# A change to a kernel

A Trainium2 kernel in Tile for eight cores. Each change is traced through the code before it is run; then its result is given, and at the end why.

## The inputs

From the reference program:

~~~python
kernel_name = 'mk_macaron_d1_jaxref_r8_fc5962'
_drawn_inputs = setup_float32
def setup_float32(seed: int=0):
    np.random.seed(seed)
    _w = jnp.asarray
    def _L0_attn_setup():
        import jax, jax.numpy as jnp
        import numpy as np
        B, S, D, H = (2, 256, 128, 16)
        HD = D // H
        MAX_BIAS = 8.0
        def _alibi_bias(T, Sk, dtype):
            slopes = (2.0 ** (-MAX_BIAS / H)) ** jnp.arange(1, H + 1, dtype=dtype)
            qpos = jnp.arange(T)[:, None]
            kpos = jnp.arange(Sk)[None, :]
            rel = -jnp.abs(kpos - qpos).astype(dtype)
            return slopes[:, None, None] * rel[None]
        key = jax.random.key(0)
        ks = jax.random.split(key, 5)
        sc = 1.0 / np.sqrt(D)
        return {'x': jax.random.normal(ks[0], (B, S, D), jnp.float32), 'Wq': jax.random.normal(ks[1], (D, D), jnp.float32) * sc, 'bq': jnp.zeros((D,), jnp.float32), 'Wk': jax.random.normal(ks[2], (D, D), jnp.float32) * sc, 'bk': jnp.zeros((D,), jnp.float32), 'Wv': jax.random.normal(ks[3], (D, D), jnp.float32) * sc, 'bv': jnp.zeros((D,), jnp.float32), 'Wo': jax.random.normal(ks[4], (D, D), jnp.float32) * sc, 'bo': jnp.zeros((D,), jnp.float32)}
    _L0_attn_in = _L0_attn_setup()
    def _L0_ffn_setup():
        import jax, jax.numpy as jnp
        import numpy as np
        B, T, D, E, TOP_K = (4, 512, 128, 8, 2)
        CAPACITY_FACTOR = 1.5
        key = jax.random.key(0)
        k1, k2, k3 = jax.random.split(key, 3)
        x = jax.random.normal(k1, (B, T, D), dtype=jnp.float32)
        Wr = jax.random.normal(k2, (E, D), dtype=jnp.float32) * 0.02
        We = jax.random.normal(k3, (E, D, D), dtype=jnp.float32) * 0.02
        return {'x': x, 'Wr': Wr, 'We': We}
    _L0_ffn_in = _L0_ffn_setup()
    _d = {'L0_attn_x': _L0_attn_in['x'], 'L0_attn_Wq': _L0_attn_in['Wq'], 'L0_attn_bq': _L0_attn_in['bq'], 'L0_attn_Wk': _L0_attn_in['Wk'], 'L0_attn_bk': _L0_attn_in['bk'], 'L0_attn_Wv': _L0_attn_in['Wv'], 'L0_attn_bv': _L0_attn_in['bv'], 'L0_attn_Wo': _L0_attn_in['Wo'], 'L0_attn_bo': _L0_attn_in['bo'], 'L0_ffn_Wr': _L0_ffn_in['Wr'], 'L0_ffn_We': _L0_ffn_in['We']}
    _x0 = _d['L0_attn_x']
    _d['L0_attn_x'] = jax.random.normal(jax.random.fold_in(jax.random.key(0), 1), (16, 512, 128), dtype=_x0.dtype)
    del _x0
    return _d
def setup_float32(seed=0):
    import zlib
    import numpy as np
    out = dict(_drawn_inputs(seed))
    spreads = {'L0_attn_bq': (0.0, 0.333),
     'L0_attn_bk': (0.0, 0.8),
     'L0_attn_bv': (0.0, 0.1),
     'L0_attn_bo': (0.0, 0.1)}
    factors = {}
    for name, (base, spread) in spreads.items():
        noise = np.random.default_rng([zlib.crc32(name.encode()), seed]).standard_normal(out[name].shape)
        drawn = base * np.exp(spread * noise) if base else spread * noise
        out[name] = jnp.asarray(drawn.astype(out[name].dtype))
    for name, factor in factors.items():
        out[name] = (out[name] * factor).astype(out[name].dtype)
    return out
def setup_inputs():
    return {k: jnp.asarray(v).astype(jnp.bfloat16) for k, v in setup_float32(0).items()}
~~~

## The kernel

This version passes the check below.

~~~python
import ml_dtypes
import numpy as np
import concourse.bass as bass
from concourse import mybir
F32 = mybir.dt.float32
BF16 = mybir.dt.bfloat16
ALU = mybir.AluOpType
ACTF = mybir.ActivationFunctionType
P = 128
NT = 4
NB = 2
E = 8
H = 16
HD = 8
CAP = 193.0
EPS = 1e-5
def input_shard_spec():
    return {"L0_attn_x": (("core_a", "core_b", "hbm"), None, None)}
def _consts():
    ident = np.eye(P, dtype=np.float32)
    tri = np.triu(np.ones((P, P), np.float32), 1)
    ones = np.ones((P, P), np.float32)
    cb = np.concatenate([ident, tri, ones], axis=1).astype(ml_dtypes.bfloat16)
    slopes = (2.0 ** (-8.0 / H)) ** np.arange(1, H + 1, dtype=np.float64)
    kl = np.arange(P, dtype=np.float64)[:, None, None]
    dl = np.arange(NT, dtype=np.float64)[None, :, None]
    w = np.exp(slopes[None, None, :] * (kl - 64 - 128 * dl))
    w[w < 1.2e-38] = 0.0
    winv = np.exp(-slopes[None, :] * (np.arange(P, dtype=np.float64)[:, None] - 64))
    qmask = (np.arange(P)[:, None] % 32 // HD == np.arange(4)[None, :])
    cf = np.concatenate([w.reshape(P, NT * H), winv, qmask], axis=1).astype(np.float32)
    return cb, cf
def bcast(ap, dim, n):
    shape = list(ap.shape)
    ap = ap.unsqueeze(dim)
    return ap.to_broadcast(shape[:dim] + [n] + shape[dim:])
def kernel(tc, ins, outs):
    nc = tc.nc
    x_in = ins["L0_attn_x"]
    out = outs[0]
    cb_np, cf_np = _consts()
    cb_d = nc.inline_tensor(cb_np, name="cb_d")
    cf_d = nc.inline_tensor(cf_np, name="cf_d")
    with (
        tc.sbuf_pool(name="const", bufs=1) as cp,
        tc.sbuf_pool(name="keep", bufs=1) as kp,
        tc.sbuf_pool(name="work", bufs=3) as wk,
        tc.sbuf_pool(name="pt", bufs=6) as ptp,
        tc.psum_pool(name="ps_s", bufs=2) as ps_s,
        tc.psum_pool(name="ps_av", bufs=1) as ps_av,
        tc.psum_pool(name="ps_m", bufs=3) as ps_m,
    ):
        x_sb = [kp.tile([P, NB, P], BF16, name=f"x{i}") for i in range(NT)]
        xv = x_in[:, :, :].rearrange("b (i p) d -> i p b d", p=P)
        cb = cp.tile([P, 3 * P], BF16, name="cb")
        cf = cp.tile([P, NT * H + H + 4], F32, name="cf")
        wr = cp.tile([P, E], BF16, name="wr")
        we = cp.tile([P, E, P], BF16, name="we")
        wq = cp.tile([P, P], BF16, name="wq")
        wk_ = cp.tile([P, P], BF16, name="wk_")
        wv = cp.tile([P, P], BF16, name="wv")
        wo = cp.tile([P, P], BF16, name="wo")
        bq = cp.tile([P, 1], BF16, name="bq")
        bv = cp.tile([P, 1], BF16, name="bv")
        bo = cp.tile([P, P], BF16, name="bo")
        nc.sync.dma_start(x_sb[0][:], xv[0])
        nc.scalar.dma_start(cb[:], cb_d[:, :])
        nc.gpsimd.dma_start(we[:], ins["L0_ffn_We"][:, :, :].rearrange("e d f -> d e f"))
        nc.sync.dma_start(wr[:], ins["L0_ffn_Wr"][:, :].rearrange("e d -> d e"))
        nc.scalar.dma_start(cf[:], cf_d[:, :])
        nc.sync.dma_start(x_sb[1][:], xv[1])
        nc.sync.dma_start(wq[:], ins["L0_attn_Wq"][:, :])
        nc.scalar.dma_start(wk_[:], ins["L0_attn_Wk"][:, :])
        nc.sync.dma_start(wv[:], ins["L0_attn_Wv"][:, :])
        nc.sync.dma_start(bq[:], ins["L0_attn_bq"][:].unsqueeze(1))
        nc.sync.dma_start(x_sb[2][:], xv[2])
        nc.sync.dma_start(x_sb[3][:], xv[3])
        nc.sync.dma_start(wo[:], ins["L0_attn_Wo"][:, :])
        nc.sync.dma_start(bv[:], ins["L0_attn_bv"][:].unsqueeze(1))
        nc.sync.dma_start(bo[:], ins["L0_attn_bo"][:].unsqueeze(0).to_broadcast([P, P]))
        ident = cb[:, 0:P]
        tri = cb[:, P : 2 * P]
        ones = cb[:, 2 * P : 3 * P]
        wtab = cf[:, 0 : NT * H].rearrange("p (t h) -> p t h", h=H)
        winv = cf[:, NT * H : NT * H + H]
        qmask = cf[:, NT * H + H :]
        mhalf = cp.tile([P, NB], F32, name="mhalf")
        nc.gpsimd.memset(mhalf[:], -0.5)
        bqf = cp.tile([P, 1], F32, name="bqf")
        nc.gpsimd.tensor_copy(bqf[:], bq[:])
        bvb = cp.tile([P, P], BF16, name="bvb")
        nc.gpsimd.tensor_copy(bvb[:], bv[:].to_broadcast([P, P]))
        vp = [
            [kp.tile([P, NT - j, H, 10], BF16, name=f"vp{b}_{j}") for j in range(NT)]
            for b in range(NB)
        ]
        for j in range(NT):
            for b in range(NB):
                nc.gpsimd.memset(vp[b][j][:, :, :, 9:10], 1.0)
                nc.gpsimd.tensor_copy(
                    vp[b][j][:, :, :, 8:9], wtab[:, 0 : NT - j, :].unsqueeze(3)
                )
        bo_bc = cp.tile([P, P], F32, name="bo_bc")
        kt = [kp.tile([P, NB, P], BF16, name=f"kt{i}") for i in range(NT)]
        qm = [[kp.tile([P, 4, P], BF16, name=f"qm{b}_{i}") for i in range(NT)] for b in range(NB)]
        x1b = [kp.tile([P, NB, P], F32, name=f"x1b{i}") for i in range(NT)]
        x2 = [kp.tile([P, NB, P], F32, name=f"x2_{i}") for i in range(NT)]
        mine = kp.tile([P, NT, NB, P], BF16, name="mine")
        sels = {}
        def layernorm_T(xin, tagp):
            st = wk.tile([P, NB, 6], F32, name="st")
            mv = wk.tile([P, NB, 2], F32, name="mv")
            for b in range(NB):
                nc.vector.bn_stats(st[:, b, :], xin[:, b, :])
            for b in range(NB):
                nc.vector.bn_aggr(mv[:, b, :], st[:, b, :])
            rs = wk.tile([P, NB], F32, name="rs")
            nc.gpsimd.tensor_scalar(rs[:], mv[:, :, 1], EPS, None, ALU.add)
            nc.gpsimd.tensor_tensor(rs[:], rs[:], mhalf[:], ALU.pow)
            xn = wk.tile([P, NB, P], BF16, name="xn")
            for b in range(NB):
                nc.vector.tensor_scalar(
                    xn[:, b, :], xin[:, b, :], mv[:, b, 0:1], rs[:, b : b + 1],
                    ALU.subtract, ALU.mult,
                )
            tp = ps_m.tile([P, NB, P], BF16, name="tp", tag="m")
            for b in range(NB):
                nc.tensor.transpose(tp[:, b, :], xn[:, b, :], ident)
            xt = wk.tile([P, NB, P], BF16, name="xt" + tagp)
            nc.vector.tensor_copy(xt[:], tp[:])
            return xt
        def moe(key, i, xin, xout):
            xt = layernorm_T(xin, "m")
            lg = ps_m.tile([P, NB, E], F32, name="lg", tag="m")
            for b in range(NB):
                nc.tensor.matmul(lg[:, b, :], xt[:, b, :], wr[:], start=True, stop=True)
            m8 = wk.tile([P, NB, 8], F32, name="m8")
            for b in range(NB):
                nc.vector.max(m8[:, b, :], lg[:, b, :])
            sel = kp.tile([P, NB, E], BF16, name=f"sel{key}{i}")
            sels[key, i] = sel
            nc.vector.tensor_tensor(
                sel[:], lg[:], m8[:, :, 1:2].to_broadcast([P, NB, E]), ALU.is_ge
            )
            dl = wk.tile([P, NB, E], F32, name="dl")
            nc.vector.tensor_tensor(
                dl[:], lg[:], m8[:, :, 0:1].to_broadcast([P, NB, E]), ALU.subtract
            )
            pos = ps_m.tile([P, NB, E], F32, name="pos", tag="m")
            for j in range(i + 1):
                nc.tensor.matmul(
                    pos[:], tri if j == i else ones, sels[key, j][:],
                    start=(j == 0), stop=(j == i),
                )
            ex = wk.tile([P, NB, E], F32, name="ex")
            nc.scalar.activation(ex[:], dl[:], ACTF.Exp)
            es = wk.tile([P, NB, E], F32, name="es")
            nc.vector.tensor_tensor(es[:], ex[:], sel[:], ALU.mult)
            den = wk.tile([P, NB], F32, name="den")
            nc.vector.tensor_reduce(den[:], es[:], axis=mybir.AxisListType.X, op=ALU.add)
            rd = wk.tile([P, NB], F32, name="rd")
            nc.vector.reciprocal(rd[:], den[:])
            gk = wk.tile([P, NB, E], F32, name="gk")
            nc.vector.scalar_tensor_tensor(gk[:], pos[:], CAP, es[:], ALU.is_lt, ALU.mult)
            g = wk.tile([P, NB, E], F32, name="g")
            nc.vector.scalar_tensor_tensor(
                g[:], gk[:], 0.5, rd[:].unsqueeze(2).to_broadcast([P, NB, E]),
                ALU.mult, ALU.mult,
            )
            yg = wk.tile([P, E, NB, P], BF16, name="yg")
            for b in range(NB):
                for hf in range(2):
                    y = ps_m.tile([P, 4, P], F32, name="y", tag="m")
                    nc.tensor.matmul(
                        y[:], xt[:, b, :], we[:, 4 * hf : 4 * hf + 4, :], start=True, stop=True
                    )
                    nc.vector.tensor_tensor(
                        yg[:, 4 * hf : 4 * hf + 4, b, :], y[:],
                        g[:, b, 4 * hf : 4 * hf + 4].unsqueeze(2).to_broadcast([P, 4, P]),
                        ALU.mult,
                    )
            mo = ps_m.tile([P, NB, P], F32, name="mo", tag="m")
            for e in range(E):
                nc.tensor.matmul(
                    mo[:], ident, yg[:, e, :, :], start=(e == 0), stop=(e == E - 1)
                )
            nc.vector.tensor_tensor(xout, xin[:], mo[:], ALU.add)
        def qkv(i, x1):
            xt = layernorm_T(x1, "a")
            nc.gpsimd.tensor_tensor(
                x1b[i][:], x1[:], bo_bc[:].unsqueeze(1).to_broadcast([P, NB, P]), ALU.add
            )
            qk = ps_m.tile([P, 2, NB, P], F32, name="qk", tag="m")
            nc.tensor.matmul(qk[:, 0], wq[:], xt[:], start=True, stop=True)
            nc.tensor.matmul(qk[:, 1], wk_[:], xt[:], start=True, stop=True)
            nc.vector.tensor_copy(kt[i][:], qk[:, 1])
            for b in range(NB):
                nc.vector.scalar_tensor_tensor(
                    qm[b][i][:], qk[:, 0, b, :].unsqueeze(1).to_broadcast([P, 4, P]),
                    bqf[:], qmask.unsqueeze(2).to_broadcast([P, 4, P]), ALU.add, ALU.mult,
                )
            v = ps_m.tile([P, NB, P], F32, name="v", tag="m")
            for b in range(NB):
                nc.tensor.matmul(v[:, b, :], xt[:, b, :], wv[:], start=True, stop=True)
            for b in range(NB):
                nd = NT - i
                vb = v[:, b, :].rearrange("p (h d) -> p h d", d=HD)
                nc.vector.tensor_tensor(
                    vp[b][i][:, :, :, 0:8],
                    vb.unsqueeze(1).to_broadcast([P, nd, H, HD]),
                    wtab[:, 0:nd, :].unsqueeze(3).to_broadcast([P, nd, H, HD]),
                    ALU.mult,
                )
        def attn(i, b):
            av = ps_av.tile([P, H, 10], F32, name="av")
            n = 0
            for j in range(i + 1):
                for hf in range(2):
                    s = ps_s.tile([P, 2, 4, P], F32, name="s")
                    for g2 in range(2):
                        r = 32 * (2 * hf + g2)
                        nc.tensor.matmul(
                            s[:, g2], kt[j][r : r + 32, b, :], qm[b][i][r : r + 32, :, :],
                            start=True, stop=True,
                        )
                    pt = ptp.tile([P, 8, P], BF16, name="pt")
                    nc.scalar.activation(
                        pt[:], s[:].rearrange("p a c q -> p (a c) q"), ACTF.Exp,
                        scale=float(HD) ** -0.5,
                    )
                    if j == i:
                        nc.gpsimd.affine_select(
                            out=pt[:], in_=pt[:], pattern=[[0, 8], [1, P]],
                            compare_op=ALU.is_ge, fill=0.0, base=0, channel_multiplier=-1,
                        )
                    for hh in range(8):
                        h = 8 * hf + hh
                        nc.tensor.matmul(
                            av[:, h, :], pt[:, hh, :], vp[b][j][:, i - j, h, :],
                            start=(n == 0), stop=(n == 16 * (i + 1) - 1),
                            skip_group_check=True,
                        )
                        n += 1
            rc = wk.tile([P, H], F32, name="rc")
            nc.vector.reciprocal(rc[:], av[:, :, 8])
            o = wk.tile([P, H, HD], BF16, name="o")
            nc.vector.tensor_tensor(
                o[:], av[:, :, 0:8], rc[:].unsqueeze(2).to_broadcast([P, H, HD]), ALU.mult
            )
            ot_ps = ps_m.tile([P, P], BF16, name="ot_ps", tag="m")
            nc.tensor.transpose(ot_ps[:], o[:].rearrange("p h d -> p (h d)"), ident)
            ot = wk.tile([P, P], BF16, name="ot")
            nc.vector.tensor_copy(ot[:], ot_ps[:])
            wo_ps = ps_m.tile([P, P], F32, name="wo_ps", tag="m")
            nc.tensor.matmul(wo_ps[:], ot[:], wo[:], start=True, stop=True)
            nc.vector.tensor_tensor(x2[i][:, b, :], x1b[i][:, b, :], wo_ps[:], ALU.add)
        x1 = [kp.tile([P, NB, P], F32, name=f"x1_{i}") for i in range(NT)]
        moe("a", 0, x_sb[0], x1[0][:])
        bop = ps_m.tile([P, P], F32, name="bop", tag="m")
        nc.tensor.matmul(bop[:], bvb[:], wo[:], start=True, stop=True)
        nc.vector.tensor_tensor(bo_bc[:], bop[:], bo[:], ALU.add)
        qkv(0, x1[0])
        for i in range(NT):
            for b in range(NB):
                attn(i, b)
            if i + 1 < NT:
                moe("a", i + 1, x_sb[i + 1], x1[i + 1][:])
                qkv(i + 1, x1[i + 1])
            moe("b", i, x2[i], mine[:, i])
        every = kp.tile([P, 8, NT * NB * P], BF16, name="every")
        with tc.collective(
            replica_groups=[list(range(8))], shared_outs=[every[:]], sems=1
        ) as cc:
            (recv,) = cc.sems
            cc.remote_dma_broadcast_einops(
                every[:], mine[:].rearrange("p i b d -> p (i b d)"),
                remote_sem=recv, repeat="R p f -> S p R f",
            )
            cc.wait_inc(recv, 16, acquire=[every[:]])
        ov = out[:, :, :].rearrange("(r b) (i p) d -> r p i b d", b=NB, p=P)
        engs = [nc.sync, nc.scalar]
        for r in range(8):
            ev = every[:, r, :].rearrange("p (i b d) -> p i b d", b=NB, d=P)
            for b in range(NB):
                engs[(r + b) % 2].dma_start(out=ov[r, :, :, b], in_=ev[:, :, b])
~~~

## The check

Each version is built for the chip and then run in the instruction-level simulator with its race detector on. The run must end, and the outputs must be finite and agree with the reference within bounds. A version can fail by a data race, a semaphore race, a deadlock, NaN or inf, wrong values, a read of memory that it has not written, or a refusal by the build. The simulator fills memory that was never written with NaN and refuses most reads of bytes that still belong to an earlier tile. Tile gives a tile its slot at its first write; tiles of one tag take their slots in the order in which the code first writes them, while other ready work may be reordered; a deadlock over slots is found when the kernel is built. The race detector takes semaphore waits and drains, with what follows from them, as order. Queue order serves between TensorE's matmuls and transposes, except in the row-tile case below; on another engine it does not order a compute instruction's write after an earlier compute instruction's read, whatever the distance. It also counts as data races, when nothing orders them, two engines on one PSUM bank and 32-partition quadrant, reads included; two matmuls from different row tiles of one tiling mode into one bank and quadrant; and two Pool instructions in which different Q7 cores both read or both write the same 16 partitions, the cores being counted from each operand's start partition. A wait on an engine's compute instruction covers its earlier compute instructions. Most reads of SBUF or PSUM bytes last written under another tensor's name are refused, padding included.

## Change 1, to the kernel above

~~~diff
--- before.py
+++ after.py
@@ -87,9 +87,7 @@
         mhalf = cp.tile([P, NB], F32, name="mhalf")
         nc.gpsimd.memset(mhalf[:], -0.5)
         bqf = cp.tile([P, 1], F32, name="bqf")
-        nc.gpsimd.tensor_copy(bqf[:], bq[:])
         bvb = cp.tile([P, P], BF16, name="bvb")
-        nc.gpsimd.tensor_copy(bvb[:], bv[:].to_broadcast([P, P]))
         vp = [
             [kp.tile([P, NT - j, H, 10], BF16, name=f"vp{b}_{j}") for j in range(NT)]
             for b in range(NB)
@@ -97,40 +95,47 @@
         for j in range(NT):
             for b in range(NB):
                 nc.gpsimd.memset(vp[b][j][:, :, :, 9:10], 1.0)
-                nc.gpsimd.tensor_copy(
-                    vp[b][j][:, :, :, 8:9], wtab[:, 0 : NT - j, :].unsqueeze(3)
-                )
         bo_bc = cp.tile([P, P], F32, name="bo_bc")
         kt = [kp.tile([P, NB, P], BF16, name=f"kt{i}") for i in range(NT)]
         qm = [[kp.tile([P, 4, P], BF16, name=f"qm{b}_{i}") for i in range(NT)] for b in range(NB)]
         x1b = [kp.tile([P, NB, P], F32, name=f"x1b{i}") for i in range(NT)]
-        x2 = [kp.tile([P, NB, P], F32, name=f"x2_{i}") for i in range(NT)]
+        x2 = [kp.tile([P, NB, P], BF16, name=f"x2_{i}") for i in range(NT)]
         mine = kp.tile([P, NT, NB, P], BF16, name="mine")
         sels = {}
-        def layernorm_T(xin, tagp):
+        def setup_late():
+            nc.gpsimd.tensor_copy(bvb[:], bv[:].to_broadcast([P, P]))
+            bop = ps_m.tile([P, P], F32, name="bop", tag="m")
+            nc.tensor.matmul(bop[:], bvb[:], wo[:], start=True, stop=True)
+            nc.vector.tensor_tensor(bo_bc[:], bop[:], bo[:], ALU.add)
+        def stats(xin):
             st = wk.tile([P, NB, 6], F32, name="st")
             mv = wk.tile([P, NB, 2], F32, name="mv")
             for b in range(NB):
                 nc.vector.bn_stats(st[:, b, :], xin[:, b, :])
-            for b in range(NB):
                 nc.vector.bn_aggr(mv[:, b, :], st[:, b, :])
+            ve = wk.tile([P, NB], F32, name="ve")
             rs = wk.tile([P, NB], F32, name="rs")
-            nc.gpsimd.tensor_scalar(rs[:], mv[:, :, 1], EPS, None, ALU.add)
-            nc.gpsimd.tensor_tensor(rs[:], rs[:], mhalf[:], ALU.pow)
-            xn = wk.tile([P, NB, P], BF16, name="xn")
+            nc.vector.tensor_scalar(ve[:], mv[:, :, 1], EPS, None, ALU.add)
+            nc.gpsimd.tensor_tensor(rs[:], ve[:], mhalf[:], ALU.pow)
+            return mv, rs
+        def transposed(xc, act):
+            tp = ps_m.tile([P, NB, P], BF16, name="tp", tag="m")
+            for b in range(NB):
+                nc.tensor.transpose(tp[:, b, :], xc[:, b, :], ident)
+            xt = wk.tile([P, NB, P], BF16, name="xt")
+            if act:
+                nc.scalar.copy(xt[:], tp[:])
+            else:
+                nc.vector.tensor_copy(xt[:], tp[:])
+            return xt
+        def moe(key, i, xin, xout, act=False):
+            mv, rs = stats(xin)
+            xc = wk.tile([P, NB, P], BF16, name="xc")
             for b in range(NB):
                 nc.vector.tensor_scalar(
-                    xn[:, b, :], xin[:, b, :], mv[:, b, 0:1], rs[:, b : b + 1],
-                    ALU.subtract, ALU.mult,
-                )
-            tp = ps_m.tile([P, NB, P], BF16, name="tp", tag="m")
-            for b in range(NB):
-                nc.tensor.transpose(tp[:, b, :], xn[:, b, :], ident)
-            xt = wk.tile([P, NB, P], BF16, name="xt" + tagp)
-            nc.vector.tensor_copy(xt[:], tp[:])
-            return xt
-        def moe(key, i, xin, xout):
-            xt = layernorm_T(xin, "m")
+                    xc[:, b, :], xin[:, b, :], mv[:, b, 0:1], None, ALU.subtract
+                )
+            xt = transposed(xc, act)
             lg = ps_m.tile([P, NB, E], F32, name="lg", tag="m")
             for b in range(NB):
                 nc.tensor.matmul(lg[:, b, :], xt[:, b, :], wr[:], start=True, stop=True)
@@ -142,31 +147,30 @@
             nc.vector.tensor_tensor(
                 sel[:], lg[:], m8[:, :, 1:2].to_broadcast([P, NB, E]), ALU.is_ge
             )
-            dl = wk.tile([P, NB, E], F32, name="dl")
-            nc.vector.tensor_tensor(
-                dl[:], lg[:], m8[:, :, 0:1].to_broadcast([P, NB, E]), ALU.subtract
-            )
+            mid = wk.tile([P, NB], F32, name="mid")
+            nc.vector.tensor_tensor(mid[:], m8[:, :, 0], m8[:, :, 1], ALU.add)
+            dd = wk.tile([P, NB, E], F32, name="dd")
+            nc.vector.scalar_tensor_tensor(
+                dd[:], mid[:].unsqueeze(2).to_broadcast([P, NB, E]), -0.5, lg[:],
+                ALU.mult, ALU.add,
+            )
+            rsb = rs[:].unsqueeze(2).to_broadcast([P, NB, E])
+            dr = wk.tile([P, NB, E], F32, name="dr")
+            nc.vector.tensor_tensor(dr[:], dd[:], rsb, ALU.mult)
+            th = wk.tile([P, NB, E], F32, name="th")
+            nc.scalar.activation(th[:], dr[:], ACTF.Tanh)
             pos = ps_m.tile([P, NB, E], F32, name="pos", tag="m")
             for j in range(i + 1):
                 nc.tensor.matmul(
                     pos[:], tri if j == i else ones, sels[key, j][:],
                     start=(j == 0), stop=(j == i),
                 )
-            ex = wk.tile([P, NB, E], F32, name="ex")
-            nc.scalar.activation(ex[:], dl[:], ACTF.Exp)
-            es = wk.tile([P, NB, E], F32, name="es")
-            nc.vector.tensor_tensor(es[:], ex[:], sel[:], ALU.mult)
-            den = wk.tile([P, NB], F32, name="den")
-            nc.vector.tensor_reduce(den[:], es[:], axis=mybir.AxisListType.X, op=ALU.add)
-            rd = wk.tile([P, NB], F32, name="rd")
-            nc.vector.reciprocal(rd[:], den[:])
-            gk = wk.tile([P, NB, E], F32, name="gk")
-            nc.vector.scalar_tensor_tensor(gk[:], pos[:], CAP, es[:], ALU.is_lt, ALU.mult)
+            gs = wk.tile([P, NB, E], F32, name="gs")
+            nc.vector.scalar_tensor_tensor(gs[:], pos[:], CAP, sel[:], ALU.is_lt, ALU.mult)
+            gr = wk.tile([P, NB, E], F32, name="gr")
+            nc.vector.scalar_tensor_tensor(gr[:], gs[:], 0.25, rsb, ALU.mult, ALU.mult)
             g = wk.tile([P, NB, E], F32, name="g")
-            nc.vector.scalar_tensor_tensor(
-                g[:], gk[:], 0.5, rd[:].unsqueeze(2).to_broadcast([P, NB, E]),
-                ALU.mult, ALU.mult,
-            )
+            nc.vector.scalar_tensor_tensor(g[:], th[:], 1.0, gr[:], ALU.add, ALU.mult)
             yg = wk.tile([P, E, NB, P], BF16, name="yg")
             for b in range(NB):
                 for hf in range(2):
@@ -185,15 +189,22 @@
                     mo[:], ident, yg[:, e, :, :], start=(e == 0), stop=(e == E - 1)
                 )
             nc.vector.tensor_tensor(xout, xin[:], mo[:], ALU.add)
-        def qkv(i, x1):
-            xt = layernorm_T(x1, "a")
+        def qkv(i, x1, act=False):
+            mv, rs = stats(x1)
+            xn = wk.tile([P, NB, P], BF16, name="xn")
+            for b in range(NB):
+                nc.vector.tensor_scalar(
+                    xn[:, b, :], x1[:, b, :], mv[:, b, 0:1], rs[:, b : b + 1],
+                    ALU.subtract, ALU.mult,
+                )
+            xt = transposed(xn, act)
             nc.gpsimd.tensor_tensor(
                 x1b[i][:], x1[:], bo_bc[:].unsqueeze(1).to_broadcast([P, NB, P]), ALU.add
             )
             qk = ps_m.tile([P, 2, NB, P], F32, name="qk", tag="m")
             nc.tensor.matmul(qk[:, 0], wq[:], xt[:], start=True, stop=True)
             nc.tensor.matmul(qk[:, 1], wk_[:], xt[:], start=True, stop=True)
-            nc.vector.tensor_copy(kt[i][:], qk[:, 1])
+            nc.scalar.copy(kt[i][:], qk[:, 1])
             for b in range(NB):
                 nc.vector.scalar_tensor_tensor(
                     qm[b][i][:], qk[:, 0, b, :].unsqueeze(1).to_broadcast([P, 4, P]),
@@ -254,19 +265,27 @@
             wo_ps = ps_m.tile([P, P], F32, name="wo_ps", tag="m")
             nc.tensor.matmul(wo_ps[:], ot[:], wo[:], start=True, stop=True)
             nc.vector.tensor_tensor(x2[i][:, b, :], x1b[i][:, b, :], wo_ps[:], ALU.add)
-        x1 = [kp.tile([P, NB, P], F32, name=f"x1_{i}") for i in range(NT)]
-        moe("a", 0, x_sb[0], x1[0][:])
-        bop = ps_m.tile([P, P], F32, name="bop", tag="m")
-        nc.tensor.matmul(bop[:], bvb[:], wo[:], start=True, stop=True)
-        nc.vector.tensor_tensor(bo_bc[:], bop[:], bo[:], ALU.add)
-        qkv(0, x1[0])
+        x1 = [kp.tile([P, NB, P], BF16, name=f"x1_{i}") for i in range(NT)]
+        moe("a", 0, x_sb[0], x1[0][:], act=True)
+        nc.gpsimd.tensor_copy(bqf[:], bq[:])
+        for j in range(NT):
+            for b in range(NB):
+                nc.gpsimd.tensor_copy(
+                    vp[b][j][:, :, :, 8:9], wtab[:, 0 : NT - j, :].unsqueeze(3)
+                )
+        qkv(0, x1[0], act=True)
+        setup_late()
+        moe("a", 1, x_sb[1], x1[1][:], act=True)
+        qkv(1, x1[1], act=True)
         for i in range(NT):
             for b in range(NB):
                 attn(i, b)
-            if i + 1 < NT:
-                moe("a", i + 1, x_sb[i + 1], x1[i + 1][:])
-                qkv(i + 1, x1[i + 1])
-            moe("b", i, x2[i], mine[:, i])
+            if i + 2 < NT:
+                moe("a", i + 2, x_sb[i + 2], x1[i + 2][:])
+                qkv(i + 2, x1[i + 2])
+            if i >= 1:
+                moe("b", i - 1, x2[i - 1], mine[:, i - 1])
+        moe("b", NT - 1, x2[NT - 1], mine[:, NT - 1])
         every = kp.tile([P, 8, NT * NB * P], BF16, name="every")
         with tc.collective(
             replica_groups=[list(range(8))], shared_outs=[every[:]], sems=1
~~~

### Trace

1. The hunks, in order.
 - Setup: the Pool copies into `bqf`, `bvb` and column 8 of `vp` leave the prologue. The memsets of column 9 and of `mhalf` stay. `x2` becomes BF16.
 - New `setup_late()`: `bvb` copy, `bop` matmul (tag "m"), then the write of `bo_bc`.
 - `layernorm_T` is split into `stats` (`st`, `mv`, new `ve`, `rs`) and `transposed` (`tp`, `xt`, copied by ScalarE if `act`).
 - `moe`: `xc` is centred only; `mid`, `dd`, `dr`, `th`, `gs`, `gr` replace `dl`, `ex`, `es`, `den`, `rd`, `gk`.
 - `qkv`: its own `xn`; `kt` is copied by ScalarE.
 - Main: `x1` becomes BF16; the order is now `moe a 0`, Pool copies, `qkv(0)`, `setup_late()`, `moe a 1`, `qkv(1)`, then the loop with look-ahead 2 and `moe b` one trip late.

2. `bqf` and `vp` column 8: is each written before it is read? `nc.gpsimd.tensor_copy(bqf[:], bq[:])` and the column-8 loop are traced before `qkv(0, x1[0], act=True)`. The reader of `bqf` is the `qm` instruction inside `qkv`; the reader of column 8 is the `av` matmul in `attn`, later still. Columns 0:8 come from `qkv`, column 9 from the memset. Column 8 and column 9 are both written on Pool over all 128 partitions, with `wtab` from `cf`, whose load is traced earlier. Closed by the placement of both copies above `qkv(0`.

3. `stats`: `st[:, b]` is written and aggregated per `b`; `mv[:, b]` follows. `ve` is written by VectorE from `mv[:, :, 1]`, and `rs` by Pool as `ve` to the power `mhalf`. All are SBUF, FP32, so Pool may touch them. `mhalf` is still set by the retained memset. The old in-place Pool pair on `rs` is gone, replaced by a cross-engine dependency that Tile's semaphores cover. Nothing is open here.

4. Gate arithmetic: does the tanh form equal the softmax over the top two? Write l1 ≥ l2 for the unscaled logits, r for `rs`. `mid` = l1 + l2 and `dd` = l − (l1 + l2)/2, so the top entry is (l1 − l2)/2 and the second is its negative. `dr` = r·`dd`. The softmax weight of the top one is sigmoid(r(l1 − l2)) = 0.5(1 + tanh(r(l1 − l2)/2)) = 0.5(1 + `th`). The old `g` was 0.5 times that weight; now `g` = (`th` + 1)·`gs`·0.25·r. The coefficient 0.25 is 0.5·0.5, and r restores the scale that `xc` lacks in `y`. Since r > 0, the selection and the max are unchanged by the missing scale. With no entry masked, `gs` is (pos < CAP)·sel. The values agree up to bf16 rounding.

5. Operand legality of the new lines. `dd` has `lg` in PSUM as one tensor input and `mid` in SBUF; `gs` has `pos` in PSUM and `sel` in SBUF; each has one PSUM input, which the Trainium skill's PSUM page allows for a VectorE instruction. `gr`, `dr` and `g` are SBUF only. `nc.scalar.copy(xt[:], tp[:])` and the `kt` copy read PSUM and write SBUF. Writes to PSUM stay TensorE's. Tile serialises the two engines on one bank, so `qk` read by ScalarE (`kt`) and by VectorE (`qm`) is kept apart. Closed.

6. Slots. `wk` has 3 buffers per tag. Within one `moe`, `rs` lives from `stats` to `gr`, `xt` to the last `y` matmul, and neither is written again in that call, so at most one tile of each tag is needed at a time. The shared `xt` tag alternates moe, qkv, moe, with each user finishing its reads from earlier work. Tag "m" has 3 buffers: `tp`, `lg`, `pos` are first written in that order. `lg` is last read by `dd`, before `pos` is needed by `gs`; the next "m" tiles, four `y` then `mo`, wait only on releases of earlier ones. `pos` waits on `sels[key, j]`, written from `lg`. No cycle appears. PSUM: `s` is 1024 fp32, two banks, times 2 is 4; `av` 640 bytes per partition (160 fp32), one bank; "m" 3 banks of at most 2 KiB; 8 in all, as before.

7. Main loop by hand. Before the loop, x1[0], x1[1] and their `kt`, `qm`, `vp` exist. Trip i = 0: `attn(0, ·)`, then `moe a 2`, `qkv(2)`; no `moe b`. Trip i = 1: `attn(1, ·)` uses `kt[0]`, `kt[1]`; `moe a 3`, `qkv(3)`; `moe b 0` on `x2[0]`, written in trip 0. Trip i = 3: `attn(3, ·)`, then `moe b 2`; after the loop `moe b 3`. The selections run 0, 1, 2, 3 for both keys, so `sels[key, j]` for j ≤ i always exists. `mine[:, 0..3]` is complete before the broadcast. Closed by the order of the calls.

8. `bo_bc`: who writes it before its first read? The first instruction in the changed code that reads it is in `qkv`:
 `x1b[i][:], x1[:], bo_bc[:].unsqueeze(1).to_broadcast([P, NB, P]), ALU.add`
 This line is kept as context, so `qkv(0)` executes it. The only writer is `nc.vector.tensor_tensor(bo_bc[:], bop[:], bo[:], ALU.add)`, now inside `setup_late()`. The main part reads:
 `qkv(0, x1[0], act=True)` and then `setup_late()`.
 The function definition near the top does not run anything; the single call comes after `qkv(0)`. The old code had the `bop` matmul and the `bo_bc` write between `moe("a", 0, ...)` and `qkv(0, ...)`.

9. Could the scheduler reorder so the write comes first? Tile tracks RAW, WAR and WAW by access history in the order of tracing. The Pool read of `bo_bc` is traced first with no earlier writer, so the later write becomes a WAR dependent of that read: it is ordered behind the read, not in front. `bo_bc` has bufs=1 in `cp` and no other write, memset or load. Its slot also comes only at a first write, which lies after the read. So no schedule gives the read defined bytes: all 128×128 floats are unwritten when `x1b[0]` is formed.

10. How far does it reach? `x1b[0]` feeds `x2[0]` in `attn(0, b)` and then `mine[:, 0]`. If the read were let through, NaN would spread there; but the read of never-written memory is met before any NaN reaches an output. `qkv(1)` to `qkv(3)` come after `setup_late()` and are sound.

11. Remaining places. `bvb` is written in `setup_late()` immediately before its matmul, with `bv` and `wo` loaded early. BF16 `x1` and `x2` only round the residual; `bn_stats` and the subtractions take BF16 inputs as `x_sb` already did.

12. Ranking. The one fault found is certain on every schedule: `qkv(0)` reads `bo_bc` before its only write. The gate algebra, the slots and the loop shift all close. The forecast is a failure by a read of a tile never written, whether noticed as the kernel is traced or in the simulator; NaN in the output is the less likely label for the same fault.

Verdict before the run: it reads memory that it has not written, or goes out of bounds (chance of passing: 3 in 100).

### Result

The version read memory that it had not written, or went out of bounds.

~~~text
concourse.bass_interp.WorkerFailure: Worker process crashed during simulation: 1 (exit code 1), 2 (exit code 1), 3 (exit code 1), 4 (exit code 1), 5 (exit code 1), 6 (exit code 1), 7 (exit code 1), 8 (exit code 1)
Worker 1 raised RuntimeError: Attempt to read data for sbuf tensor bo_bc_165 (id: 32) accessed memory that's uninitialized
(The other workers' errors are in this exception's `raised`, and on stderr.)
~~~

## Trying a fix

Steps 8 and 9 of the trace already found this fault. The message's sbuf tensor bo_bc_165 is the tile `bo_bc`, read by the Pool add into `x1b[0]` within `qkv(0, x1[0], act=True)`; its only write sits in `setup_late()`, called one line too late. Swapping the two calls supplies the write first.

~~~diff
--- before.py
+++ after.py
@@ -274,6 +274,6 @@
                     vp[b][j][:, :, :, 8:9], wtab[:, 0 : NT - j, :].unsqueeze(3)
                 )
+        setup_late()
         qkv(0, x1[0], act=True)
-        setup_late()
         moe("a", 1, x_sb[1], x1[1][:], act=True)
         qkv(1, x1[1], act=True)
~~~

With `setup_late()` traced before `qkv(0, ...)`, the VectorE write of `bo_bc` precedes all four Pool reads, and Tile orders each read behind it. The `bop` tile takes its "m" slot after `mo` of the first moe, as in the passing kernel, so the bank total stays 8. What remains is what the first fault hid: a selection near a tie moved by the uncentred scale or by BF16 `x1` and `x2`, and the SBUF total, which the build already accepted. Chance of passing: 88 in 100.

The patched version passed the check.

The run confirms that the swap cures the fault; the patched version was not run on a chip. It gives up the deferral of the `bop` work past `qkv(0`. Taking the `x1b[0]` add out of `qkv` until after `setup_late()` would be another place to mend. The forecast's "uncentred scale" is wrong: `xc` is centred and lacks only the factor `rs`.

## Why change 1 failed

The rule that decides comes from the message, no read of unwritten SBUF, with the code's order. In the passing kernel the `bop` matmul and the write of `bo_bc` stood between `moe("a", 0, ...)` and `qkv(0, x1[0])`, which protected the read. By the code a chip would be harmed: `x1b[0]` would take whatever bytes lie there in place of the output bias (not run).

The trace in hindsight. Steps 8 and 9 decided it, and they hold. Step 6 is wrong that `moe` and `qkv` alternate on the `xt` tag throughout: after `qkv(3)` the four `moe b` calls follow one another with no `qkv` between them. Each call still needs only one `xt` at a time, so its conclusion on the slots stands. The message settles what step 12 left open: the fault was met in the simulator, not while building. The patched version, which differs from the failing one only in that call's place, also bears out the gate algebra of step 4, the slots of step 6 and the shifted loop of step 7 as far as the check goes.

To carry over. When a change gathers setup code into a helper that is called later, find each tile the helper alone writes and check that its call stands before the first call that reads it, readers inside unchanged lines of other functions included.
